# A change to a kernel

A Trainium2 kernel in Tile for eight cores. Each change is traced through the code before it is run; then its result is given, and at the end why.

## The inputs

From the reference program:

~~~python
kernel_name = 'mk_seq_postln_d1_jaxref_r8_e239b9'
~~~

The reference program's inputs, by name, type and shape, before any split over the cores:

~~~text
L0_attn_x: bfloat16 [4, 1024, 128]
L0_attn_W_attn: bfloat16 [384, 128]
L0_attn_b_attn: bfloat16 [384]
L0_attn_W_proj: bfloat16 [128, 128]
L0_attn_b_proj: bfloat16 [128]
L0_ffn_Wr: bfloat16 [128, 8]
L0_ffn_br: bfloat16 [8]
L0_ffn_W1: bfloat16 [8, 128, 512]
L0_ffn_b1: bfloat16 [8, 512]
L0_ffn_W2: bfloat16 [8, 512, 128]
L0_ffn_b2: bfloat16 [8, 128]
~~~

## The kernel

This version passes the check below.

~~~python
import math
from contextlib import ExitStack
import ml_dtypes
import numpy as np
import concourse.bass as bass
import concourse.tile as tile
from concourse import mybir
from concourse.kernels.custom_comms.operand import get_peer_info
from concourse.libnrt import ArmIdentity
F32 = mybir.dt.float32
BF16 = mybir.dt.bfloat16
ALU = mybir.AluOpType
ACTF = mybir.ActivationFunctionType
ENG = mybir.EngineType
PSUM = bass.MemoryType.PSUM
T, C, NH, HD, E, H = 1024, 128, 16, 8, 8, 512
NM = 4
NKB = 8
def input_shard_spec():
    return {"L0_attn_x": (("core_a", "core_b"), None, None)}
def _tables():
    theta = 1.0 / 10000.0 ** (2.0 * np.arange(HD // 2, dtype=np.float32) / HD)
    seq = np.arange(1, T + 1, dtype=np.float32)
    ang = np.einsum("n,d->nd", seq, theta).astype(np.float32)
    ang = np.concatenate([ang, ang], axis=-1)
    f = (np.cos(ang) + np.sin(ang)).astype(np.float32)
    fk = np.tile(f.T, (NH, 1))
    fq = np.stack([fk[:, j::2] for j in range(2)])
    k = np.arange(128)[:, None]
    i = np.arange(64)[None, :]
    tri = np.stack([(2 * i + j >= k) for j in range(2)]).astype(np.float32)
    rmask = np.zeros((128, 4), np.float32)
    for p in range(128):
        rmask[p, (p // HD) % 4] = 1.0
    return (np.ascontiguousarray(fk), np.ascontiguousarray(fq), tri, rmask,
            np.eye(128, dtype=np.float32))
def phys_of_rank(arm, r):
    base = arm.logical - arm.logical % 8
    for k in range(128):
        a = ArmIdentity(k, n=128)
        if a.logical == base + r:
            return a.pa
    raise AssertionError
ORDER = (1, 3, 2, 0)
SENDS = ((1, 3), (2, 0))
def kernel(tc, ins, outs):
    nc = tc.nc
    x_in = ins["L0_attn_x"][0]
    out = outs[0]
    fk_np, fq_np, tri_np, rmask_np, id_np = _tables()
    fk_d = nc.inline_tensor(fk_np, name="fk_tab")
    fq_d = nc.inline_tensor(fq_np, name="fq_tab")
    tri_d = nc.inline_tensor(tri_np.astype(ml_dtypes.bfloat16), name="tri_tab")
    rmask_d = nc.inline_tensor(rmask_np, name="rmask_tab")
    id_d = nc.inline_tensor(id_np, name="id_tab")
    jv = nc.sync.snap(nc.sync.partition_id() & 1)
    with ExitStack() as ctx:
        P = lambda name, bufs=1, **kw: ctx.enter_context(tc.tile_pool(name=name, bufs=bufs, **kw))
        cst = P("cst")
        wk = P("wk", 4)
        pp = P("pp", 10)
        ps_s = P("ps_s", 2, space=PSUM)
        ps_a = P("ps_a", 1, space=PSUM)
        ps_m = P("ps_m", 1, space=PSUM)
        ps_h = P("ps_h", 2, space=PSUM)
        C1 = lambda shape, dt, name: cst.tile(shape, dt, name=name)
        xk = C1([128, NKB, C], BF16, "xk")
        wa = C1([128, 3, C], BF16, "wa")
        xq = C1([128, NM, C], BF16, "xq")
        idf = C1([128, 128], F32, "idf")
        fk = C1([128, T], F32, "fk")
        fq = C1([128, 512], F32, "fq")
        tri = C1([128, 64], BF16, "tri")
        ba = C1([128, 3], BF16, "ba")
        rmask = C1([128, 4], F32, "rmask")
        bv = C1([128, C], BF16, "bv")
        bp = C1([128, C], BF16, "bp")
        wp = C1([128, C], BF16, "wp")
        wr = C1([128, E], BF16, "wr")
        wr0 = C1([128, E], BF16, "wr0")
        w1 = C1([128, E, H], BF16, "w1")
        w1r = C1([128, E, H], BF16, "w1r")
        w2 = C1([128, E, 4, C], BF16, "w2")
        b2z = C1([128, E, C], BF16, "b2z")
        xv = x_in.rearrange("(m p two) c -> two p m c", two=2, p=128)
        nc.sync.dma_start(out=xk[:, 0:4, :], in_=x_in[0:512, :].rearrange("(k p) c -> p k c", p=128))
        nc.scalar.dma_start(out=wa[:], in_=ins["L0_attn_W_attn"].rearrange("(s o) c -> o s c", s=3))
        nc.sync.dma_start(out=xq[:], in_=xv[bass.ds(jv, 1)].squeeze(0))
        nc.scalar.dma_start(out=fk[:, 0:512], in_=fk_d[:, 0:512])
        nc.sync.dma_start(out=fq[:], in_=fq_d[bass.ds(jv, 1)].squeeze(0))
        nc.sync.dma_start(out=tri[:], in_=tri_d[bass.ds(jv, 1)].squeeze(0))
        nc.sync.dma_start(out=xk[:, 4:8, :], in_=x_in[512:1024, :].rearrange("(k p) c -> p k c", p=128))
        nc.sync.dma_start(out=fk[:, 512:1024], in_=fk_d[:, 512:1024])
        nc.sync.dma_start(out=wp[:], in_=ins["L0_attn_W_proj"][:, :])
        nc.sync.dma_start(out=idf[:], in_=id_d[:, :])
        nc.sync.dma_start(out=w1[0:127], in_=ins["L0_ffn_W1"][:, 0:127, :].rearrange("e d h -> d e h"))
        nc.sync.dma_start(out=w1r[:], in_=ins["L0_ffn_W1"][:, 127, :].partition_broadcast(128))
        nc.sync.dma_start(out=w1[127:128, :, :], in_=ins["L0_ffn_b1"].rearrange("e (o h) -> o e h", o=1))
        nc.sync.dma_start(out=w2[:], in_=ins["L0_ffn_W2"].rearrange("e (p c) d -> p e c d", c=4))
        idb = C1([128, 128], BF16, "idb")
        nc.gpsimd.memset(idb[:], 1.0)
        nc.gpsimd.affine_select(idb[:], idb[:], [[-1, 128]], ALU.is_equal, 0.0, base=0, channel_multiplier=1)
        with nc.allow_non_contiguous_dma("small bias columns"):
            nc.gpsimd.dma_start(out=ba[:], in_=ins["L0_attn_b_attn"].rearrange("(s o) -> o s", s=3))
        nc.gpsimd.dma_start(out=rmask[:], in_=rmask_d[:, :])
        nc.gpsimd.dma_start(out=bv[:], in_=ins["L0_attn_b_attn"][256:384].partition_broadcast(128))
        nc.gpsimd.dma_start(out=bp[:], in_=ins["L0_attn_b_proj"][:].partition_broadcast(128))
        nc.gpsimd.dma_start(out=wr[0:127], in_=ins["L0_ffn_Wr"][0:127, :])
        nc.gpsimd.dma_start(out=wr0[:], in_=ins["L0_ffn_Wr"][127, :].partition_broadcast(128))
        nc.gpsimd.dma_start(out=wr[127:128], in_=ins["L0_ffn_br"][:].rearrange("(o e) -> o e", o=1))
        vx = C1([128, NKB, NH, HD + 1], BF16, "vx")
        nc.vector.memset(vx[:], 1.0)
        pd = [[C1([128, 8, 128], BF16, f"pd{i}{g}") for g in range(2)] for i in range(2)]
        for t in pd[0] + pd[1]:
            nc.vector.memset(t[:], 0.0)
        x1b = [C1([128, C], BF16, f"x1b{m}") for m in range(NM)]
        x1T = [C1([128, C], F32, f"x1T{m}") for m in range(NM)]
        for t in x1b + x1T:
            nc.gpsimd.memset(t[:], 1.0)
        mhalf = C1([128, 1], F32, "mhalf")
        nc.gpsimd.memset(mhalf[:], -0.5)
        nc.gpsimd.memset(b2z[:], 0.0)
        nc.gpsimd.dma_start(out=b2z[127:128, :, :], in_=ins["L0_ffn_b2"].rearrange("e (o d) -> o e d", o=1))
        land = C1([128, 7, NM, C], BF16, "land")
        ob = C1([128, NM, C], BF16, "ob")
        baf = C1([128, 3], F32, "baf")
        wrf = C1([128, E], F32, "wrf")
        wT = C1([128, 3, C], BF16, "wT")
        wpT = C1([128, C], BF16, "wpT")
        xkT = C1([128, T], BF16, "xkT")
        xqT = C1([128, 512], BF16, "xqT")
        kT = C1([128, T], BF16, "kT")
        qT = C1([128, 512], BF16, "qT")
        qm = C1([128, NM, 4, 128], BF16, "qm")
        xr = C1([128, NM, C], F32, "xr")
        scale = 1.0 / math.sqrt(HD)
        def keys_T(a, eng):
            px = ps_h.tile([128, 512], BF16, name="px", tag="h")
            for q in range(4):
                nc.tensor.transpose(px[:, q * 128:(q + 1) * 128], xk[:, a * 4 + q, :], idb[:])
            eng(xkT[:, a * 512:(a + 1) * 512], px[:])
        def keys_K(a):
            pk = ps_h.tile([128, 512], F32, name="pk", tag="h")
            sl = slice(a * 512, (a + 1) * 512)
            nc.tensor.matmul(pk[:], wT[:, 1, :], xkT[:, sl], start=True, stop=True)
            nc.vector.scalar_tensor_tensor(kT[:, sl], pk[:], baf[:, 1:2], fk[:, sl], op0=ALU.add, op1=ALU.mult)
        def keys_V(a):
            pv = ps_h.tile([128, 4, C], F32, name="pv", tag="h")
            for q in range(4):
                nc.tensor.matmul(pv[:, q, :], xkT[:, (a * 4 + q) * 128:(a * 4 + q + 1) * 128], wT[:, 2, :], start=True, stop=True)
            nc.vector.tensor_tensor(
                vx[:, a * 4:(a + 1) * 4, :, 0:HD],
                pv[:].rearrange("p k (h d) -> p k h d", h=NH),
                bv[:].rearrange("p (h d) -> p h d", h=NH).unsqueeze(1).to_broadcast([128, 4, NH, HD]),
                op=ALU.add)
        def rest():
            keys_V(0)
            yield
            keys_T(1, nc.vector.tensor_copy)
            yield
            keys_K(1)
            yield
            keys_V(1)
            yield
            nc.gpsimd.tensor_tensor(xr[:], xq[:], bp[:].unsqueeze(1).to_broadcast([128, NM, C]), op=ALU.add)
            nc.gpsimd.tensor_tensor(wrf[0:127], wr[0:127], wr0[0:127], op=ALU.subtract)
            pt = ps_h.tile([128, C], BF16, name="ptp", tag="h")
            nc.tensor.transpose(pt[:], wp[:], idb[:])
            nc.vector.tensor_copy(wpT[:], pt[:])
            yield
            for e in range(E):
                nc.gpsimd.tensor_tensor(w1[0:127, e, :], w1[0:127, e, :], w1r[0:127, e, :], op=ALU.subtract)
                yield
        def rstd(mv):
            ve = wk.tile([128, 1], F32, name="ve")
            nc.gpsimd.tensor_scalar(ve[:], mv[:, 1:2], 1e-5, None, op0=ALU.add)
            rs = wk.tile([128, 1], F32, name="rs")
            nc.gpsimd.tensor_tensor(rs[:], ve[:], mhalf[:], op=ALU.pow)
            return rs
        def stats(z):
            st = wk.tile([128, 6], F32, name="st")
            nc.vector.bn_stats(st[:], z[:])
            mv = wk.tile([128, 2], F32, name="mv")
            nc.vector.bn_aggr(mv[:], st[:])
            return mv
        tail = [False]
        busy_mo = [None]
        def post(m, acc):
            rec = wk.tile([128, NH, 1], F32, name="rec")
            nc.vector.reciprocal(rec[:], acc[:, :, HD:HD + 1])
            y = wk.tile([128, NH, HD], BF16, name="y")
            nc.vector.tensor_tensor(y[:], acc[:, :, 0:HD], rec[:].to_broadcast([128, NH, HD]), op=ALU.mult)
            yield
            yp = ps_h.tile([128, 128], BF16, name="yp", tag="h")
            nc.tensor.transpose(yp[:], y[:].rearrange("p h d -> p (h d)"), idb[:])
            yT = wk.tile([128, 128], BF16, name="yT")
            nc.vector.tensor_copy(yT[:], yp[:])
            yield
            zp = ps_h.tile([128, C], F32, name="zp", tag="h")
            nc.tensor.matmul(zp[:], yT[:], wpT[:], start=True, stop=True)
            z = wk.tile([128, C], F32, name="z")
            nc.vector.tensor_tensor(z[:], zp[:], xr[:, m, :], op=ALU.add)
            mv = stats(z)
            rs = rstd(mv)
            yield
            yield
            x1 = wk.tile([128, C], F32, name="x1")
            nc.vector.tensor_scalar(x1[:], z[:], mv[:, 0:1], rs[:], op0=ALU.subtract, op1=ALU.mult)
            nc.gpsimd.tensor_copy(x1b[m][:, 0:127], x1[:, 0:127])
            yield
            xp = ps_h.tile([128, C], F32, name="xp", tag="h")
            nc.tensor.transpose(xp[:], x1[:], idf[:])
            nc.vector.tensor_copy(x1T[m][0:127], xp[0:127])
            yield
            lp = ps_h.tile([128, E], F32, name="lp", tag="h")
            nc.tensor.matmul(lp[:], x1T[m][:], wrf[:], start=True, stop=True)
            lg = wk.tile([128, E], F32, name="lg")
            nc.vector.tensor_copy(lg[:], lp[:])
            top = wk.tile([128, 8], F32, name="top")
            nc.vector.max(top[:], lg[:])
            nm = wk.tile([128, 1], F32, name="nm")
            nc.vector.tensor_scalar(nm[:], top[:, 0:1], -1.0, None, op0=ALU.mult)
            yield
            ex = wk.tile([128, E], F32, name="ex")
            nc.scalar.activation(ex[:], lg[:], ACTF.Exp, bias=nm[:])
            yield
            em = wk.tile([128, E, 1], F32, name="em")
            sm = wk.tile([128, 1], F32, name="sm")
            nc.vector.scalar_tensor_tensor(em[:, :, 0], lg[:], top[:, 1:2], ex[:], op0=ALU.is_ge, op1=ALU.mult, accum_out=sm[:])
            D = wk.tile([128, E, 128], BF16, name="D")
            nc.gpsimd.affine_select(D[:], em[:].to_broadcast([128, E, 128]), [[0, E], [-1, 128]],
                                    ALU.is_equal, 0.0, base=0, channel_multiplier=1)
            rsm = wk.tile([128, 1], F32, name="rsm")
            nc.vector.reciprocal(rsm[:], sm[:])
            yield
            yield
            xg = wk.tile([128, E, 128], BF16, name="xg")
            for a in range(2):
                gp_ = ps_h.tile([128, 4, 128], F32, name="gp_", tag="h")
                nc.tensor.matmul(gp_[:], x1b[m][:], D[:, a * 4:(a + 1) * 4, :], start=True, stop=True)
                (nc.scalar.copy if tail[0] and a else nc.vector.tensor_copy)(xg[:, a * 4:(a + 1) * 4, :], gp_[:])
                yield
            while busy_mo[0] is not None:
                yield
            busy_mo[0] = m
            mo = ps_m.tile([128, C], F32, name="mo")
            prev = None
            def out_mm(e, hb):
                for c in range(4):
                    nc.tensor.matmul(mo[:], hb[:, c, :], w2[:, e, c, :], start=(e == 0 and c == 0), stop=False)
                nc.tensor.matmul(mo[:], xg[:, e, :], b2z[:, e, :], start=False, stop=(e == E - 1))
            for e in range(E):
                hp = (ps_s if tail[0] else ps_h).tile([128, 4, 128], F32, name="hp", tag="s" if tail[0] else "h")
                for c in range(4):
                    nc.tensor.matmul(hp[:, c, :], w1[:, e, :].rearrange("p (q c) -> p c q", c=4)[:, c, :], xg[:, e, :], start=True, stop=True)
                hb = wk.tile([128, 4, 128], BF16, name="hb")
                if tail[0] and e % 2:
                    nc.scalar.activation(hb[:], hp[:], ACTF.Relu)
                else:
                    nc.vector.tensor_scalar(hb[:], hp[:], 0.0, None, op0=ALU.max)
                if prev is not None:
                    out_mm(*prev)
                prev = (e, hb)
                yield
            out_mm(*prev)
            z2 = wk.tile([128, C], F32, name="z2")
            nc.vector.scalar_tensor_tensor(z2[:], mo[:], rsm[:], x1[:], op0=ALU.mult, op1=ALU.add)
            busy_mo[0] = None
            mv2 = stats(z2)
            rs2 = rstd(mv2)
            yield
            yield
            nc.vector.tensor_scalar(ob[:, m, :], z2[:], mv2[:, 0:1], rs2[:], op0=ALU.subtract, op1=ALU.mult)
        with tc.manual_schedule(engines={ENG.PE, ENG.Activation, ENG.DVE, ENG.Pool}):
            nc.vector.tensor_copy(baf[:], ba[:])
            pt = ps_h.tile([128, 3, C], BF16, name="pt", tag="h")
            for s in range(3):
                nc.tensor.transpose(pt[:, s, :], wa[:, s, :], idb[:])
            nc.scalar.copy(wT[:], pt[:])
            keys_T(0, nc.vector.tensor_copy)
            px = ps_s.tile([128, 512], BF16, name="pxq", tag="s")
            for q in range(4):
                nc.tensor.transpose(px[:, q * 128:(q + 1) * 128], xq[:, q, :], idb[:])
            nc.scalar.copy(xqT[:], px[:])
            pq = ps_s.tile([128, 512], F32, name="pq", tag="s")
            nc.tensor.matmul(pq[:], wT[:, 0, :], xqT[:], start=True, stop=True)
            keys_K(0)
            nc.vector.scalar_tensor_tensor(qT[:], pq[:], baf[:, 0:1], fq[:], op0=ALU.add, op1=ALU.mult)
            for r in range(4):
                o, i = qm[:, :, r, :], qT[:].rearrange("p (m q) -> p m q", m=NM)
                if r % 2 == 0:
                    nc.vector.tensor_scalar(o, i, rmask[:, r:r + 1], None, op0=ALU.mult)
                else:
                    nc.scalar.activation(o, i, ACTF.Copy, scale=rmask[:, r:r + 1])
            nc.gpsimd.memset(land[:], 0.0)
            nc.gpsimd.tensor_copy(wrf[:], wr[:])
            halves = []
            for n, m in enumerate(ORDER):
                kbs = [2 * m, 2 * m + 1] + list(range(2 * m))
                for i, kb in enumerate(kbs):
                    for gp in range(2):
                        halves.append((n, m, kb, gp, i == 0 and gp == 0, i == len(kbs) - 1 and gp == 1))
            accs = {}
            gens = [rest()]
            avq = []
            def av(item):
                (n, m, kb, gp, first, last), p = item
                if first:
                    accs[m] = ps_a.tile([128, NH, HD + 1], F32, name="acc", tag="acc")
                acc = accs[m]
                for hh in range(8):
                    h = gp * 8 + hh
                    nc.tensor.matmul(acc[:, h, :], p[:, hh, :], vx[:, kb, h, :],
                                     start=(first and hh == 0), stop=last, skip_group_check=True)
                if last:
                    gens.append(post(m, acc))
            def step():
                for g in list(gens):
                    try:
                        next(g)
                    except StopIteration:
                        gens.remove(g)
            for i, hs in enumerate(halves):
                n, m, kb, gp, first, last = hs
                half = kb == 2 * m + 1
                nq = 64 if half else 128
                q0 = 128 - nq
                s = ps_s.tile([128, 2, 512], F32, name="s", tag="s")
                for gi in range(2):
                    g = gp * 2 + gi
                    rows = slice(32 * g, 32 * g + 32)
                    nc.tensor.matmul(
                        s[:, gi, 0:4 * nq].rearrange("p (r q) -> p r q", r=4),
                        kT[rows, kb * 128:(kb + 1) * 128], qm[rows, m, :, q0:128],
                        start=True, stop=True, tile_position=(32 * g, 0))
                p = pd[n % 2][gp] if half else pp.tile([128, 8, 128], BF16, name="p")
                nc.scalar.activation(
                    p[:, :, q0:128].rearrange("p (g r) q -> p g r q", g=2),
                    s[:, :, 0:4 * nq].rearrange("p g (r q) -> p g r q", r=4), ACTF.Exp, scale=scale)
                lag = 2
                if kb >= 2 * m:
                    eng = nc.vector if half or n == NM - 1 else nc.gpsimd
                    sl = p[:, :, q0:q0 + 64]
                    eng.tensor_tensor(sl, sl, tri[:].unsqueeze(1).to_broadcast([128, 8, 64]), op=ALU.mult)
                    lag = 2 if n == NM - 1 else 4
                avq.append((i + lag, (hs, p)))
                while avq and avq[0][0] <= i:
                    av(avq.pop(0)[1])
                step()
            while avq:
                av(avq.pop(0)[1])
            tail[0] = True
            while gens:
                step()
        with tc.collective(replica_groups=[list(range(8))], shared_outs=[land[:]], sems=len(SENDS)) as cc:
            for arm in tc.SwitchCoreId([ENG.Pool], n=128):
                r = arm.logical % 8
                tgt = phys_of_rank(arm, 0)
                if not r:
                    cc.wait_entry_barrier(synchronizes=[land[:]])
                    tot = sum(bin(get_peer_info(phys_of_rank(arm, s), arm.pa).peer_dma_mask).count("1") for s in range(1, 8))
                for recv, ms in zip(cc.sems, SENDS):
                    if r:
                        info = get_peer_info(arm.pa, tgt)
                        for m in ms:
                            cc.remote_dma(land[:, r - 1, m, :], ob[:, m, :], remote_sem=recv,
                                          pid=info.peer_pid, routing_id=info.peer_routing_id,
                                          dma_engine_mask=info.peer_dma_mask)
                    else:
                        cc.wait_inc(recv, tot * len(ms), acquire=[land[:, :, m, :] for m in ms])
        ov = out.rearrange("b (m p j) c -> b j m p c", m=NM, j=2)
        engs = [nc.sync, nc.scalar]
        k = 0
        for ms in SENDS:
            for m in ms:
                for r in range(8):
                    src = ob[:, m, :] if r == 0 else land[:, r - 1, m, :]
                    engs[k % 2].dma_start(out=ov[r // 2, r % 2, m], in_=src)
                    k += 1
~~~

## The check

Each version is built for the chip and then run in the instruction-level simulator with its race detector on. The run must end, and the outputs must be finite and agree with the reference within bounds. A version can fail by a data race, a semaphore race, a deadlock, NaN or inf, wrong values, a read of memory that it has not written, or a refusal by the build. The simulator fills memory that was never written with NaN and refuses most reads of bytes that still belong to an earlier tile. Tile gives a tile its slot at its first write; tiles of one tag take their slots in the order in which the code first writes them, while other ready work may be reordered; a deadlock over slots is found when the kernel is built.

## Change 1, to the kernel above

~~~diff
--- before.py
+++ after.py
@@ -49,11 +49,12 @@
     out = outs[0]
     fk_np, fq_np, tri_np, rmask_np, id_np = _tables()
     fk_d = nc.inline_tensor(fk_np, name="fk_tab")
-    fq_d = nc.inline_tensor(fq_np, name="fq_tab")
     tri_d = nc.inline_tensor(tri_np.astype(ml_dtypes.bfloat16), name="tri_tab")
     rmask_d = nc.inline_tensor(rmask_np, name="rmask_tab")
     id_d = nc.inline_tensor(id_np, name="id_tab")
     jv = nc.sync.snap(nc.sync.partition_id() & 1)
+    jpe = nc.tensor.snap(nc.tensor.partition_id() & 1)
+    jdv = nc.vector.snap(nc.vector.partition_id() & 1)
     with ExitStack() as ctx:
         P = lambda name, bufs=1, **kw: ctx.enter_context(tc.tile_pool(name=name, bufs=bufs, **kw))
         cst = P("cst")
@@ -69,7 +70,6 @@
         xq = C1([128, NM, C], BF16, "xq")
         idf = C1([128, 128], F32, "idf")
         fk = C1([128, T], F32, "fk")
-        fq = C1([128, 512], F32, "fq")
         tri = C1([128, 64], BF16, "tri")
         ba = C1([128, 3], BF16, "ba")
         rmask = C1([128, 4], F32, "rmask")
@@ -81,23 +81,24 @@
         w1 = C1([128, E, H], BF16, "w1")
         w1r = C1([128, E, H], BF16, "w1r")
         w2 = C1([128, E, 4, C], BF16, "w2")
-        b2z = C1([128, E, C], BF16, "b2z")
+        b2p = C1([128, C], BF16, "b2p")
         xv = x_in.rearrange("(m p two) c -> two p m c", two=2, p=128)
         nc.sync.dma_start(out=xk[:, 0:4, :], in_=x_in[0:512, :].rearrange("(k p) c -> p k c", p=128))
         nc.scalar.dma_start(out=wa[:], in_=ins["L0_attn_W_attn"].rearrange("(s o) c -> o s c", s=3))
-        nc.sync.dma_start(out=xq[:], in_=xv[bass.ds(jv, 1)].squeeze(0))
-        nc.scalar.dma_start(out=fk[:, 0:512], in_=fk_d[:, 0:512])
-        nc.sync.dma_start(out=fq[:], in_=fq_d[bass.ds(jv, 1)].squeeze(0))
+        nc.sync.dma_start(out=fk[:, 0:512], in_=fk_d[:, 0:512])
         nc.sync.dma_start(out=tri[:], in_=tri_d[bass.ds(jv, 1)].squeeze(0))
         nc.sync.dma_start(out=xk[:, 4:8, :], in_=x_in[512:1024, :].rearrange("(k p) c -> p k c", p=128))
         nc.sync.dma_start(out=fk[:, 512:1024], in_=fk_d[:, 512:1024])
+        nc.sync.dma_start(out=xq[:], in_=xv[bass.ds(jv, 1)].squeeze(0))
         nc.sync.dma_start(out=wp[:], in_=ins["L0_attn_W_proj"][:, :])
-        nc.sync.dma_start(out=idf[:], in_=id_d[:, :])
         nc.sync.dma_start(out=w1[0:127], in_=ins["L0_ffn_W1"][:, 0:127, :].rearrange("e d h -> d e h"))
         nc.sync.dma_start(out=w1r[:], in_=ins["L0_ffn_W1"][:, 127, :].partition_broadcast(128))
         nc.sync.dma_start(out=w1[127:128, :, :], in_=ins["L0_ffn_b1"].rearrange("e (o h) -> o e h", o=1))
+        nc.sync.dma_start(out=idf[:], in_=id_d[:, :])
         nc.sync.dma_start(out=w2[:], in_=ins["L0_ffn_W2"].rearrange("e (p c) d -> p e c d", c=4))
         idb = C1([128, 128], BF16, "idb")
+        zz = C1([128, 512], BF16, "zz")
+        nc.vector.memset(zz[:], 0.0)
         nc.gpsimd.memset(idb[:], 1.0)
         nc.gpsimd.affine_select(idb[:], idb[:], [[-1, 128]], ALU.is_equal, 0.0, base=0, channel_multiplier=1)
         with nc.allow_non_contiguous_dma("small bias columns"):
@@ -109,26 +110,38 @@
         nc.gpsimd.dma_start(out=wr0[:], in_=ins["L0_ffn_Wr"][127, :].partition_broadcast(128))
         nc.gpsimd.dma_start(out=wr[127:128], in_=ins["L0_ffn_br"][:].rearrange("(o e) -> o e", o=1))
         vx = C1([128, NKB, NH, HD + 1], BF16, "vx")
-        nc.vector.memset(vx[:], 1.0)
         pd = [[C1([128, 8, 128], BF16, f"pd{i}{g}") for g in range(2)] for i in range(2)]
-        for t in pd[0] + pd[1]:
-            nc.vector.memset(t[:], 0.0)
         x1b = [C1([128, C], BF16, f"x1b{m}") for m in range(NM)]
         x1T = [C1([128, C], F32, f"x1T{m}") for m in range(NM)]
         for t in x1b + x1T:
             nc.gpsimd.memset(t[:], 1.0)
         mhalf = C1([128, 1], F32, "mhalf")
         nc.gpsimd.memset(mhalf[:], -0.5)
-        nc.gpsimd.memset(b2z[:], 0.0)
-        nc.gpsimd.dma_start(out=b2z[127:128, :, :], in_=ins["L0_ffn_b2"].rearrange("e (o d) -> o e d", o=1))
-        land = C1([128, 7, NM, C], BF16, "land")
-        ob = C1([128, NM, C], BF16, "ob")
+        nc.gpsimd.memset(b2p[:], 0.0)
+        nc.gpsimd.dma_start(out=b2p[0:8, :], in_=ins["L0_ffn_b2"][:, :])
+        gT = [C1([128, 128], BF16, f"gT{m}") for m in range(NM)]
+        for t in gT:
+            nc.gpsimd.memset(t[:], 0.0)
+        eps = C1([128, 1], F32, "eps")
+        nc.gpsimd.memset(eps[:], 1e-5)
+        land = C1([128, NM, 8, C], BF16, "land")
+        nc.gpsimd.memset(land[:], 0.0)
+        kTg = C1([128, 4, T], BF16, "kTg")
+        for g in range(4):
+            nc.vector.memset(kTg[:, g, 0:512], 0.0)
+        nc.vector.memset(vx[:, 0:4], 1.0)
+        nc.gpsimd.memset(vx[:, 4:8], 1.0)
+        for t in pd[0]:
+            nc.gpsimd.memset(t[:], 0.0)
+        for g in range(4):
+            nc.gpsimd.memset(kTg[:, g, 512:1024], 0.0)
+        for t in pd[1]:
+            nc.gpsimd.memset(t[:], 0.0)
         baf = C1([128, 3], F32, "baf")
         wrf = C1([128, E], F32, "wrf")
         wT = C1([128, 3, C], BF16, "wT")
         wpT = C1([128, C], BF16, "wpT")
         xkT = C1([128, T], BF16, "xkT")
-        xqT = C1([128, 512], BF16, "xqT")
         kT = C1([128, T], BF16, "kT")
         qT = C1([128, 512], BF16, "qT")
         qm = C1([128, NM, 4, 128], BF16, "qm")
@@ -139,11 +152,27 @@
             for q in range(4):
                 nc.tensor.transpose(px[:, q * 128:(q + 1) * 128], xk[:, a * 4 + q, :], idb[:])
             eng(xkT[:, a * 512:(a + 1) * 512], px[:])
-        def keys_K(a):
+        def keys_K(lo, n):
             pk = ps_h.tile([128, 512], F32, name="pk", tag="h")
-            sl = slice(a * 512, (a + 1) * 512)
-            nc.tensor.matmul(pk[:], wT[:, 1, :], xkT[:, sl], start=True, stop=True)
-            nc.vector.scalar_tensor_tensor(kT[:, sl], pk[:], baf[:, 1:2], fk[:, sl], op0=ALU.add, op1=ALU.mult)
+            sl = slice(lo, lo + n)
+            nc.tensor.matmul(pk[:, 0:n], wT[:, 1, :], xkT[:, sl], start=True, stop=True)
+            nc.vector.scalar_tensor_tensor(kT[:, sl], pk[:, 0:n], baf[:, 1:2], fk[:, sl], op0=ALU.add, op1=ALU.mult)
+        def keys_G(lo, n, engs):
+            for g in range(4):
+                r, sl = slice(32 * g, 32 * g + 32), slice(lo, lo + n)
+                engs[g % len(engs)](kTg[r, g, sl], kT[r, sl])
+        def queries(a):
+            pq = ps_s.tile([128, 256], F32, name="pq", tag="s")
+            nc.tensor.matmul(pq[:], wT[:, 0, :], xkT[:, bass.ds(jpe + 512 * a, 256, 2)], start=True, stop=True)
+            nc.vector.scalar_tensor_tensor(qT[:, 256 * a:256 * a + 256], pq[:], baf[:, 0:1],
+                                           fk[:, bass.ds(jdv + 512 * a, 256, 2)], op0=ALU.add, op1=ALU.mult)
+        def q_mask(a, r, eng):
+            o = qm[:, 2 * a:2 * a + 2, r, :]
+            i = qT[:, 256 * a:256 * a + 256].rearrange("p (m q) -> p m q", m=2)
+            if eng is nc.scalar:
+                nc.scalar.activation(o, i, ACTF.Copy, scale=rmask[:, r:r + 1])
+            else:
+                eng.tensor_scalar(o, i, rmask[:, r:r + 1], None, op0=ALU.mult)
         def keys_V(a):
             pv = ps_h.tile([128, 4, C], F32, name="pv", tag="h")
             for q in range(4):
@@ -158,20 +187,33 @@
             yield
             keys_T(1, nc.vector.tensor_copy)
             yield
-            keys_K(1)
+            keys_K(512, 512)
+            keys_G(512, 512, [nc.vector.tensor_copy, nc.gpsimd.tensor_copy])
             yield
             keys_V(1)
             yield
+            queries(1)
+            yield
+            for r in range(4):
+                q_mask(1, r, nc.vector)
             nc.gpsimd.tensor_tensor(xr[:], xq[:], bp[:].unsqueeze(1).to_broadcast([128, NM, C]), op=ALU.add)
+            nc.gpsimd.tensor_copy(wrf[:], wr[:])
             nc.gpsimd.tensor_tensor(wrf[0:127], wr[0:127], wr0[0:127], op=ALU.subtract)
+            yield
             pt = ps_h.tile([128, C], BF16, name="ptp", tag="h")
             nc.tensor.transpose(pt[:], wp[:], idb[:])
             nc.vector.tensor_copy(wpT[:], pt[:])
             yield
             for e in range(E):
-                nc.gpsimd.tensor_tensor(w1[0:127, e, :], w1[0:127, e, :], w1r[0:127, e, :], op=ALU.subtract)
+                nc.vector.tensor_tensor(w1[0:127, e, :], w1[0:127, e, :], w1r[0:127, e, :], op=ALU.subtract)
                 yield
         def rstd(mv):
+            if tail[0]:
+                lv = wk.tile([128, 1], F32, name="lv")
+                nc.scalar.activation(lv[:], mv[:, 1:2], ACTF.Ln, bias=eps[:])
+                rs = wk.tile([128, 1], F32, name="rs")
+                nc.scalar.activation(rs[:], lv[:], ACTF.Exp, scale=-0.5)
+                return rs
             ve = wk.tile([128, 1], F32, name="ve")
             nc.gpsimd.tensor_scalar(ve[:], mv[:, 1:2], 1e-5, None, op0=ALU.add)
             rs = wk.tile([128, 1], F32, name="rs")
@@ -224,7 +266,7 @@
             ex = wk.tile([128, E], F32, name="ex")
             nc.scalar.activation(ex[:], lg[:], ACTF.Exp, bias=nm[:])
             yield
-            em = wk.tile([128, E, 1], F32, name="em")
+            em = wk.tile([128, E, 1], BF16, name="em")
             sm = wk.tile([128, 1], F32, name="sm")
             nc.vector.scalar_tensor_tensor(em[:, :, 0], lg[:], top[:, 1:2], ex[:], op0=ALU.is_ge, op1=ALU.mult, accum_out=sm[:])
             D = wk.tile([128, E, 128], BF16, name="D")
@@ -240,6 +282,10 @@
                 nc.tensor.matmul(gp_[:], x1b[m][:], D[:, a * 4:(a + 1) * 4, :], start=True, stop=True)
                 (nc.scalar.copy if tail[0] and a else nc.vector.tensor_copy)(xg[:, a * 4:(a + 1) * 4, :], gp_[:])
                 yield
+            gp_ = ps_h.tile([8, 128], F32, name="gtp", tag="h")
+            nc.tensor.matmul(gp_[:], em[:, :, 0], idb[:], start=True, stop=True)
+            nc.vector.tensor_copy(gT[m][0:8, :], gp_[:])
+            yield
             while busy_mo[0] is not None:
                 yield
             busy_mo[0] = m
@@ -247,8 +293,9 @@
             prev = None
             def out_mm(e, hb):
                 for c in range(4):
-                    nc.tensor.matmul(mo[:], hb[:, c, :], w2[:, e, c, :], start=(e == 0 and c == 0), stop=False)
-                nc.tensor.matmul(mo[:], xg[:, e, :], b2z[:, e, :], start=False, stop=(e == E - 1))
+                    nc.tensor.matmul(mo[:], hb[:, c, :], w2[:, e, c, :], start=(e == 0 and c == 0), stop=(e == E - 1 and c == 3))
+                if e == 0:
+                    nc.tensor.matmul(mo[:], gT[m][:], b2p[:], start=False, stop=False)
             for e in range(E):
                 hp = (ps_s if tail[0] else ps_h).tile([128, 4, 128], F32, name="hp", tag="s" if tail[0] else "h")
                 for c in range(4):
@@ -270,30 +317,24 @@
             rs2 = rstd(mv2)
             yield
             yield
-            nc.vector.tensor_scalar(ob[:, m, :], z2[:], mv2[:, 0:1], rs2[:], op0=ALU.subtract, op1=ALU.mult)
+            nc.vector.tensor_scalar(land[:, m, 0, :], z2[:], mv2[:, 0:1], rs2[:], op0=ALU.subtract, op1=ALU.mult)
         with tc.manual_schedule(engines={ENG.PE, ENG.Activation, ENG.DVE, ENG.Pool}):
+            warm = ps_s.tile([128, 512], F32, name="warm", tag="s")
+            for _ in range(9):
+                nc.tensor.matmul(warm[:], zz[:, 0:128], zz[:], start=True, stop=True)
             nc.vector.tensor_copy(baf[:], ba[:])
             pt = ps_h.tile([128, 3, C], BF16, name="pt", tag="h")
             for s in range(3):
                 nc.tensor.transpose(pt[:, s, :], wa[:, s, :], idb[:])
             nc.scalar.copy(wT[:], pt[:])
             keys_T(0, nc.vector.tensor_copy)
-            px = ps_s.tile([128, 512], BF16, name="pxq", tag="s")
-            for q in range(4):
-                nc.tensor.transpose(px[:, q * 128:(q + 1) * 128], xq[:, q, :], idb[:])
-            nc.scalar.copy(xqT[:], px[:])
-            pq = ps_s.tile([128, 512], F32, name="pq", tag="s")
-            nc.tensor.matmul(pq[:], wT[:, 0, :], xqT[:], start=True, stop=True)
-            keys_K(0)
-            nc.vector.scalar_tensor_tensor(qT[:], pq[:], baf[:, 0:1], fq[:], op0=ALU.add, op1=ALU.mult)
+            queries(0)
+            keys_K(256, 256)
             for r in range(4):
-                o, i = qm[:, :, r, :], qT[:].rearrange("p (m q) -> p m q", m=NM)
-                if r % 2 == 0:
-                    nc.vector.tensor_scalar(o, i, rmask[:, r:r + 1], None, op0=ALU.mult)
-                else:
-                    nc.scalar.activation(o, i, ACTF.Copy, scale=rmask[:, r:r + 1])
-            nc.gpsimd.memset(land[:], 0.0)
-            nc.gpsimd.tensor_copy(wrf[:], wr[:])
+                q_mask(0, r, nc.scalar)
+            keys_G(256, 256, [nc.vector.tensor_copy])
+            keys_K(0, 256)
+            keys_G(0, 256, [nc.vector.tensor_copy])
             halves = []
             for n, m in enumerate(ORDER):
                 kbs = [2 * m, 2 * m + 1] + list(range(2 * m))
@@ -327,12 +368,10 @@
                 q0 = 128 - nq
                 s = ps_s.tile([128, 2, 512], F32, name="s", tag="s")
                 for gi in range(2):
-                    g = gp * 2 + gi
-                    rows = slice(32 * g, 32 * g + 32)
                     nc.tensor.matmul(
                         s[:, gi, 0:4 * nq].rearrange("p (r q) -> p r q", r=4),
-                        kT[rows, kb * 128:(kb + 1) * 128], qm[rows, m, :, q0:128],
-                        start=True, stop=True, tile_position=(32 * g, 0))
+                        kTg[:, gp * 2 + gi, kb * 128:(kb + 1) * 128], qm[:, m, :, q0:128],
+                        start=True, stop=True)
                 p = pd[n % 2][gp] if half else pp.tile([128, 8, 128], BF16, name="p")
                 nc.scalar.activation(
                     p[:, :, q0:128].rearrange("p (g r) q -> p g r q", g=2),
@@ -363,17 +402,13 @@
                     if r:
                         info = get_peer_info(arm.pa, tgt)
                         for m in ms:
-                            cc.remote_dma(land[:, r - 1, m, :], ob[:, m, :], remote_sem=recv,
+                            cc.remote_dma(land[:, m, r, :], land[:, m, 0, :], remote_sem=recv,
                                           pid=info.peer_pid, routing_id=info.peer_routing_id,
                                           dma_engine_mask=info.peer_dma_mask)
                     else:
-                        cc.wait_inc(recv, tot * len(ms), acquire=[land[:, :, m, :] for m in ms])
-        ov = out.rearrange("b (m p j) c -> b j m p c", m=NM, j=2)
-        engs = [nc.sync, nc.scalar]
-        k = 0
+                        cc.wait_inc(recv, tot * len(ms), acquire=[land[:, m, 1:8, :] for m in ms])
+        ov = out.rearrange("b (m p j) c -> m p b (j c)", m=NM, j=2)
         for ms in SENDS:
-            for m in ms:
-                for r in range(8):
-                    src = ob[:, m, :] if r == 0 else land[:, r - 1, m, :]
-                    engs[k % 2].dma_start(out=ov[r // 2, r % 2, m], in_=src)
-                    k += 1
+            for k, m in enumerate(ms):
+                [nc.sync, nc.scalar][k % 2].dma_start(
+                    out=ov[m], in_=land[:, m, :, :].rearrange("p (b j) c -> p b (j c)", j=2))
~~~

### Trace

1. The diff, in order.
- `jpe` and `jdv` are snapped on PE and DVE; the `fq` table and tile go.
- `b2z` [128,8,128] becomes `b2p` [128,128]; DMAs are reordered, with `xq` and `idf` later.
- `zz` is new. Memsets of `vx`, `pd` and `land` move and change engine.
- New tiles are `gT[m]`, `eps` and `kTg` [128,4,1024]; `land` becomes [128,4,8,128]; `ob` and `xqT` go.
- `keys_K(lo, n)`, `keys_G`, `queries` and `q_mask` are new; `rest()` gains steps, and `w1` subtraction moves to DVE.
- `rstd` gains an ACT Ln/Exp path in the tail; `em` becomes BF16; a `gtp` matmul uses tag "h"; `out_mm` changes its bias term.
- The block opens with nine `warm` matmuls in tag "s".
- Scores contract 128 rows of `kTg`, without `tile_position`.
- The collective and the output DMAs use the new `land`.

2. Query indices. `xq` used token 256m + 2p + j, and column 128m + p of `qT`. With `queries(a)`, column 256a + i reads token 512a + 2i + j. For a=0, i=0 this is j; for i=128 (m=1, p=0) it is 256 + j; for a=1, i=255 it is 1022 + j, at most 1023. The last element stays inside T = 1024. The old `fq` was `fk[:, j::2]`, so column 2i+j of `fk` is the same factor. `partition_id() & 1` is the expression `jv` already uses, now on the engine that consumes it. Values agree. A bounds test that counted start + 256·2 = 1025 would object, but no printed line shows such a test.

3. Are the bytes behind `queries(0)` there? `keys_T(0, ...)` writes `xkT[:, 0:512]` first, and `fk[:, 0:512]` comes by a SP DMA traced earlier. A conservative view of the dynamic slice only adds a wait on the other `fk` DMA, which depends on no compute. For a=1, `queries(1)` comes after `keys_T(1, ...)` in `rest()`. Closed.

4. Score values. `kTg[r, g, sl]` holds rows 32g to 32g+31 of `kT` and zero elsewhere. `qm` slot r keeps rows with (p // 8) % 4 = r. Contracting 128 rows for g leaves rows 32g+8r to 32g+8r+7, which is head 4g+r, as before. Zeros come from memsets: `kTg[:, g, 0:512]` on DVE and `512:1024` on Pool, both coded before the copies. Tile orders the overlapping writes across engines. Output is 512 fp32 columns per `gi`, one 2 KiB bank each. No NaN can meet the zeros, since both operands are fully written.

5. Coded order against first use. `ORDER` begins with m=1, so kb runs 2, 3, 0, 1 over i = 0..7. `keys_K(256, 256)` with `keys_G(256, 256)` and then `keys_K(0, 256)` with its copies cover kb 0..3; `queries(0)` covers m 0 and 1. For m=3, i=8 needs kb 6 and `qm[:, 3]`. The `rest` generator advances once per i: i=0 V(0), i=1 T(1), i=2 K and G of 512..1023, i=3 V(1), i=4 `queries(1)`, i=5 the four masks and `wrf`, i=6 `wpT`, i=7..14 `w1`. All of m=3's inputs are coded by i=5. The last trips use already filled buffers.

6. Does `av` or `post` read too early? The first `av` is at i=4, with `vx[:, 2]` filled at i=0 and ones from the DVE memset. The last item of n=0 is i=7 with lag 2, so `post(1)` enters at i=9. It reads `xr` and `wpT` around i=11 (coded at 5 and 6), `wrf` later, and `w1` only after thirteen yields, near i=22, past 14. Closed.

7. PSUM slots. Tag "s" is sized by `s` at 4 KiB, two banks, times 2 gives four; `acc` one, `mo` one, "h" two: eight. `warm` takes a slot, `pq` the next, then the `s` tiles. `warm` has no reader, so its last matmul ends it. The `pq` of i=4 is read by DVE in the same step, before the next `s` is coded. `gtp` is written and read within one step too. No release depends on an instruction coded after the waiting first write, so no slot cycle appears on the in-order queues.

8. Bias of W2. The old term was row 127 of `xg` (ones times `em`) against `b2z` row 127. The new term is gT.T @ b2p with gT[e, tok] = em[tok, e], made by `em[:, :, 0]` against `idb`: [8,128], both operands BF16. Rows 8..127 of `gT` and `b2p` are zeroed by Pool, and rows 0..7 of `b2p` come by DMA afterwards. The `mo` group starts at e=0, c=0 and stops at e=7, c=3; the bias matmul sits between with `start=False`. That is one open group in the bank, which the PSUM accumulation page of the Trainium skill permits. `em` has four buffers and one allocation per m, so it survives until `gtp`.

9. `em` in BF16 with `accum_out=sm[:]`: `sm` stays F32, so the accumulator itself is not narrowed. `D` was BF16 already, so gate rounding is unchanged. The tail `rstd` gives exp(-0.5·ln(var + 1e-5)), with `eps` memset early; var + eps is positive. The activation-table page says a function outside the active set gives garbage, and that the back end places loads to prevent it. Closed.

10. Space: additions are `kTg` 8 KiB, `zz` 1 KiB, `gT` 1 KiB, `land` 1 KiB and small columns. Removals are `fq` 2 KiB, `xqT` 1 KiB, `ob` 1 KiB and 1.75 KiB of `b2z`. Growth is about 5 KiB against a total far below 208 KiB.

11. The collective. DVE writes `land[:, m, 0, :]` before `tc.collective(... shared_outs=[land[:]] ...)`. Can a peer's write meet a local access? Rank r writes only `land[:, m, r, :]` on rank 0, r = 1..7, while rank 0's DVE wrote slot 0. `shared_outs=[land[:]]` in `tc.collective`, opened after them, covers the memset and the DVE writes. On a sender, slot 0 is a source nobody writes remotely. Is the send ordered after the local DVE write? The read of `land[:, m, 0, :]` is passed to `remote_dma` as `ob` was, and `land` is named in the collective as well. Whether a source inside a shared output is refused, no printed line states.

12. Output. `acquire=[land[:, m, 1:8, :] ...]` leaves out slot 0, which is a local DVE write that Tile orders before the DMA. `ov[m]` is [128, 4, 256], with (j c) contiguous; `land[:, m]` viewed as p b (j c) maps rank 2b + j to batch b, parity j, the same as `ov[r // 2, r % 2, m]`. On nonzero ranks slots 1..7 are the memset zeros, hence finite.

13. Weighing: no certain fault was found. The riskiest new access is slot 0 of `land` as both remote source and part of a shared output; disjoint slots and the naming of `land` in the collective close it. The strided dynamic slice is next, closed by its last index 1023. The forecast is that the version passes.

Verdict before the run: it passes the check (chance of passing: 77 in 100).

### Result

The version passed the check.

## Why change 1 passed

A near version read memory that it had not written, or went out of bounds:

~~~text
concourse.bass_interp.WorkerFailure: Worker process crashed during simulation: 1 (exit code 1), 2 (exit code 1), 3 (exit code 1), 4 (exit code 1), 5 (exit code 1), 6 (exit code 1), 7 (exit code 1), 8 (exit code 1)
Worker 1 raised RuntimeError: Attempt to read data for sbuf tensor wrf_216 (id: 47) accessed memory that's partially uninitialized
(The other workers' errors are in this exception's `raised`, and on stderr.)
~~~

From that version to this one:

~~~diff
--- before.py
+++ after.py
@@ -198,4 +198,5 @@
                 q_mask(1, r, nc.vector)
             nc.gpsimd.tensor_tensor(xr[:], xq[:], bp[:].unsqueeze(1).to_broadcast([128, NM, C]), op=ALU.add)
+            nc.gpsimd.tensor_copy(wrf[:], wr[:])
             nc.gpsimd.tensor_tensor(wrf[0:127], wr[0:127], wr0[0:127], op=ALU.subtract)
             yield
~~~

The pass hangs most visibly on `wrf`. The change deletes `nc.gpsimd.tensor_copy(wrf[:], wr[:])` from the opening of the scheduled block and writes the same line inside `rest()`. The next line, `nc.gpsimd.tensor_tensor(wrf[0:127], wr[0:127], wr0[0:127], op=ALU.subtract)`, rewrites only 127 partitions. Partition 127, the router bias that the DMA into `wr[127:128]` brings, reaches `wrf` by the copy alone. `nc.tensor.matmul(lp[:], x1T[m][:], wrf[:], start=True, stop=True)` then reads all 128 partitions.

The near version differs by the absent copy only. Its message names `wrf_216` as "partially uninitialized", which fits row 127 unwritten; the message does not name the reader, and that matmul is likely it, as the only printed read of `wrf`. The deciding rule, that unwritten bytes may as a rule not be read, comes from the task's check and the message; the gap comes from the code.

Order also holds. The copy is coded in `rest()` at i=5. The first `post` enters at i=9 and codes its `lp` matmul at i=15. Copy and subtraction overlap, so Tile orders them. In the kernel before the change, the copy stood after the query masks and the memset of `land`, ahead of the first step of `rest()`.

The trace in hindsight. No single step decided the pass. Steps 5 and 6 come nearest: they put `wrf` at i=5 and its use later, but neither names partition 127 or the copy that fills it, which is what the near version shows to matter.

Step 4 is false in "Output is 512 fp32 columns per `gi`". The code writes `4 * nq`: 512 for full blocks, 256 for those with `kb == 2 * m + 1`. The output still fits one bank.

Step 1 is false in part in "Memsets of `vx`, `pd` and `land` move and change engine". The memset of `land` moves but stays on `nc.gpsimd`, and `vx[:, 0:4]` stays on `nc.vector`; only `pd` and `vx[:, 4:8]` change engine.

Step 2's doubt about a bound of 1025 and step 11's about a source inside `shared_outs` rested on unprinted builder rules; the pass settles both for the build and simulator, not for a chip (not run).

To carry over. When a change moves a full-tile copy that is followed by a write of fewer partitions, find who writes the remaining partition before the first whole-tile read.
